# A change to a kernel

A Trainium2 kernel in raw Bass. Each change is traced through the code before it is run; then its result is given, and at the end why.

## The inputs

The reference program's inputs, by name, type and shape:

~~~text
x: float32 [6250, 256]
src: int32 [206250]
dst: int32 [206250]
L0_gnn_W: float32 [3, 256, 256]
L0_gnn_al: float32 [3, 8, 32]
L0_gnn_ar: float32 [3, 8, 32]
L0_gnn_b: float32 [3, 256]
L0_mix_Wqkv: float32 [1536, 256]
L0_mix_Wout: float32 [256, 512]
L0_mix_bout: float32 [256]
L0_ffn_router_w: float32 [8, 256]
L0_ffn_w1: float32 [8, 256, 256]
L0_ffn_b1: float32 [8, 256]
L0_ffn_w2: float32 [8, 256, 256]
L0_ffn_b2: float32 [8, 256]
~~~

## The kernel

This version passes the check below. Parts that the changes do not touch are left out, as marked.

~~~python
import concourse.bass as bass
from concourse import mybir
from contextlib import ExitStack
F32 = mybir.dt.float32
BF16 = mybir.dt.bfloat16
I32 = mybir.dt.int32
U32 = mybir.dt.uint32
ALU = mybir.AluOpType
ACT = mybir.ActivationFunctionType
AX = mybir.AxisListType
P = 128
NODES, FEAT = 6250, 256
EDGES = 2 * 100000 + NODES
HEADS, HD = 8, 32
LAYERS = 3
FC = FEAT // P
# ... lines 17 to 29 stand in the diff
EPS = 1e-5
MH, MD = 8, 64
INNER = MH * MD
PAIRS = INNER // P
EXPERTS = 8
def need(eng, sem, count):
    if not isinstance(count, int) or count > 0:
        eng.wait_ge(sem, count)
def steps(eng, total, unroll, step, tail=0):
# ... lines 39 to 46 left out
def uses(n, slot, slots):
    return (n - slot) // slots
def slot_total(total, slot, slots):
    return (total - 1 - slot) // slots + 1
def heads_of(ap, width):
    return ap.rearrange("p (h k) -> p h k", k=width)
def constants(nc, T):
    with ExitStack() as ctx:
        made = ctx.enter_context(nc.semaphore("const_made"))
        with nc.Block() as block:
            @block.gpsimd
            def _(pool):
                pool.memset(T.ident[:, :], 0.0).then_inc(made, 1)
                pool.wait_ge(made, 1)
                pool.affine_select(out=T.ident[:, :], in_=T.ident[:, :], compare_op=ALU.not_equal, fill=1.0,
                                   base=0, pattern=[[-1, P]], channel_multiplier=1).then_inc(made, 1)
                pool.iota(T.row[:, :], pattern=[[1, P]], base=0, channel_multiplier=0,
# ... lines 64 to 104 stand in the diff
                count = [0]
                def link(ins, name=None):
                    count[0] += 1
                    ins.then_inc(step, 1)
                    dve.wait_ge(step, count[0])
                    if name:
                        done[name] = count[0]
# ... lines 112 to 126 stand in the diff
                link(dve.memset(edge[:, 1:8], 0.0), "edge")
                dve.wait_ge(gathered, 2 * CH * 16)
                link(dve.tensor_copy(src_f[:, :, :], src_v[:, :, :]), "src_f")
                for c in range(CH):
                    link(dve.tensor_scalar(loc[:, c, :], dst_v[:, c, :], win_base[:, c:c + 1], None, ALU.add))
                link(dve.tensor_scalar(inside[:, :, :], loc[:, :, :], 0.0, None, ALU.is_ge))
# ... lines 133 to 140 stand in the diff
                link(dve.tensor_tensor(prev[:, :, :], key[:, :, :], prev[:, :, :], ALU.not_equal))
# ... lines 142 to 175 stand in the diff
                sp.wait_ge(dtab, 16)
# ... lines 177 to 195 stand in the diff
        k[0] += 1
        ins.then_inc(sem, 1)
        dve.wait_ge(sem, k[0])
    link(dve.tensor_copy(T.er3[:, :, 0, :], T.er[:, :, :]))
    link(dve.tensor_tensor(tmp, T.er[:, :, :], T.er3[:, :, 0, :], ALU.subtract))
# ... lines 201 to 203 left out
def weights(nc, T, W, al, ar, wkv_t):
    with ExitStack() as ctx:
        def sb(name, shape, dt=F32):
            return ctx.enter_context(nc.sbuf_tensor(name, shape, dt))
# ... lines 208 to 211 left out
        loaded = ctx.enter_context(nc.semaphore("w_loaded"))
        step = ctx.enter_context(nc.semaphore("w_step"))
        with nc.Block() as block:
            @block.sync
            def _(sp):
                sp.dma_start(w_in[:, :, :, :], W.rearrange("l (c p) n -> p l c n", p=P)).then_inc(loaded, 16)
                for j, a in enumerate((al, ar)):
                    sp.dma_start(a_in[:, j, :, :], a.rearrange("l h d -> l (h d)")[None, :, :]
                                 .to_broadcast([P, LAYERS, FEAT])).then_inc(loaded, 16)
                sp.dma_start(T.wkv[:, :, :], wkv_t.rearrange("(c p) n -> p c n", p=P)).then_inc(loaded, 16)
            @block.vector
            def _(dve):
                n = [0]
                def link(ins):
                    n[0] += 1
                    ins.then_inc(step, 1)
                    dve.wait_ge(step, n[0])
                dve.wait_ge(loaded, 64)
# ... lines 230 to 242 left out
def first_nodes(nc, T, x):
    with ExitStack() as ctx:
        def sb(name, shape, dt=F32):
            return ctx.enter_context(nc.sbuf_tensor(name, shape, dt))
        def sem(name):
            return ctx.enter_context(nc.semaphore(name))
        def ps(name, shape):
            return ctx.enter_context(nc.psum_tensor(name, shape, F32))
        S = 2
# ... lines 252 to 257 left out
        rows = sb("rows", [P, S, ROW])
# ... lines 259 to 267 left out
        row_ps = ps("row_ps", [P, EXT])
# ... lines 269 to 280 left out
                def step(n, u):
                    need(sp, xn_done, n - 1)
                    sp.dma_start(xs[:, u, :], x[bass.ds(n * P, P), :]).then_inc(x_in[u], 16)
# ... lines 284 to 286 left out
                def step(n, u):
                    need(pool, xt_done, n + 1)
                    pool.dma_start(T.xt_d[bass.ds(n * P, P), :], xt[:, u, :, :].rearrange("p c n -> p (c n)")
                                   ).then_inc(xt_stored[u], 16)
                    need(pool, row_out, n + 1)
                    pool.dma_start(T.rows_d[0][bass.ds(n * P, P), :], rows[:, u, :]).then_inc(row_stored[u], 16)
# ... lines 293 to 417 left out
def mix_matrix(nc, T, wq, wo_t):
    with ExitStack() as ctx:
        def sb(name, shape, dt=F32):
            return ctx.enter_context(nc.sbuf_tensor(name, shape, dt))
# ... lines 422 to 427 left out
        loaded, cleared, diag_done, a_done, a_out, g_done, g_out = [
            ctx.enter_context(nc.semaphore("m_" + s)) for s in
            ("loaded", "cleared", "diag", "a", "a_out", "g", "g_out")]
        with nc.Block() as block:
            @block.sync
            def _(sp):
                sp.dma_start(wq_sb[:, :, :], wq.rearrange("(q p) n -> p q n", p=P)).then_inc(loaded, 16)
                sp.dma_start(wo_sb[:, :, :], wo_t.rearrange("(q p) n -> p q n", p=P)).then_inc(loaded, 16)
            @block.vector
            def _(dve):
# ... lines 438 to 450 left out
            def _(pe):
                pe.wait_ge(loaded, 32)
# ... lines 453 to 457 left out
                for c in range(FC):
                    for q in range(PAIRS):
                        t = nc.tensor.matmul(g_ps[c][:, :], wq_sb[:, q, c * P:(c + 1) * P], a_sb[:, q, :],
                                             start=(q == 0), stop=(q == PAIRS - 1))
# ... lines 462 to 492 stand in the diff
        def _(sp):
            def step(n, u):
                need(sp, S.resc_made, N0 + n - GS + 1)
                sp.dma_start(S.loc_row[:, u, :], T.loc_d[bass.ds(n * BE, BE)][None, :].to_broadcast([P, BE])
                             ).then_inc(S.tables[u], 16)
                sp.dma_start(S.flags[:, u, :], T.flag_d[bass.ds(n * BE, BE + 1)][None, :]
                             .to_broadcast([HEADS, BE + 1])).then_inc(S.tables[u], 16)
            steps(sp, NB, GS, step, tail=1)
# ... lines 501 to 522 stand in the diff
                m, b = S.fwd[:, u % 2, :], S.bwd[:, u % 2, :]
                first = isinstance(n, int) and n == 0
                need(dve, S.e_t_ready, N0 + n + 1)
# ... lines 526 to 623 stand in the diff
                t.then_inc(S.er_ready, 1)
# ... lines 625 to 631 stand in the diff
            def turn_maxima(n, u):
                need(pe, S.below_ready, N0 + n)
# ... lines 634 to 688 stand in the diff
        self.drop = sb("drop", [HEADS, 1])
        self.drop_diag = sb("drop_diag", [HEADS, HEADS])
# ... lines 691 to 701 stand in the diff
        self.summed = sem("summed")
        self.hot_t_ready = sem("hot_t_ready")
        self.er_ready = sem("er_ready")
        self.er_summed = sem("er_summed")
        self.pre_ready = sem("pre_ready")
        self.e_ready = sem("e_ready")
        self.e_t_ready = sem("e_t_ready")
# ... lines 709 to 726 stand in the diff
            return ctx.enter_context(nc.sbuf_tensor(f"u{l}_{name}", shape, dt))
        def sem(name):
            return ctx.enter_context(nc.semaphore(f"u{l}_{name}"))
# ... lines 730 to 732 left out
        z = sb("z", [P, 2, FEAT])
        zt = sb("zt", [P, 2, FC, P])
# ... lines 735 to 741 stand in the diff
        stored = [sem("stored0"), sem("stored1")]
        with nc.Block() as block:
            @block.sync
            def _(sp):
                sp.dma_start(b_sb[:, :], bias[l:l + 1, :].to_broadcast([P, FEAT])).then_inc(loaded, 16)
                def step(n, u):
                    need(sp, row_out, n + 1)
                    sp.dma_start(T.rows_d[l + 1][bass.ds(n * P, P), :], rows[:, u, :]).then_inc(stored[u], 16)
                steps(sp, NT, 2, step)
                for u in range(2):
                    sp.wait_ge(stored[u], 16 * slot_total(NT, u, 2))
            @block.vector
            def _(dve):
                dve.wait_ge(loaded, 16)
                def step(n, u):
# ... lines 757 to 762 left out
                    dve.tensor_tensor(heads_of(y[:, u, :], HD), w[:, :, 0:HD],
                                      den[:, u, :].unsqueeze(2).to_broadcast([P, HEADS, HD]), ALU.mult).then_inc(div, 1)
                    need(dve, div, n + 1)
                    dve.tensor_tensor(y[:, u, :], y[:, u, :], b_sb[:, :], ALU.add).then_inc(biased, 1)
# ... lines 767 to 774 left out
            def _(act):
                def step(n, u):
                    need(act, turned, n + 1)
                    need(act, row_done, n - 1)
                    nc.scalar.activation(zt[:, u, :, :].rearrange("p c n -> p (c n)"), zt_ps[u][:, 0:FEAT],
                                         ACT.Copy).then_inc(zt_done, 1)
                    need(act, row_done, n + 1)
                    need(act, stored[u], 16 * uses(n, u, 2))
                    nc.scalar.activation(rows[:, u, :], row_ps[u][:, 0:ROW], ACT.Copy).then_inc(row_out, 1)
                    nc.scalar.activation(T.er_flat[:, bass.ds(n * HEADS, HEADS)], row_ps[u][:, ROW:EXT],
                                         ACT.Copy).then_inc(er_done, 1)
                steps(act, NT, 2, step)
            @block.tensor
            def _(pe):
                def step(n, u):
                    turn(n, u)
                    if not isinstance(n, int) or n > 0:
                        row(n - 1, 1 - u)
                def turn(n, u):
# ... lines 794 to 798 left out
                    t.then_inc(turned, 1)
                def row(n, u):
# ... lines 801 to 809 left out
            def _(pool):
                pool.wait_ge(div, NT)
                pool.memset(T.acc[:, :], 0.0).then_inc(S.acc_cleared, 1)
def feed_forward(nc, T, bias, x, bout, router_t, w1, b1, w2, b2, out):
    with ExitStack() as ctx:
        def sb(name, shape, dt=F32):
            return ctx.enter_context(nc.sbuf_tensor("f_" + name, shape, dt))
        def sem(name):
            return ctx.enter_context(nc.semaphore("f_" + name))
        def ps(name):
            return ctx.enter_context(nc.psum_tensor("f_" + name + "_ps", [P, 512], F32))
        w1_sb = sb("w1", [P, EXPERTS, FC, FEAT])
        w2_sb = sb("w2", [P, EXPERTS, FC, FEAT])
        b1_sb = sb("b1", [P, EXPERTS, FC])
        b2_sb = sb("b2", [EXPERTS, FEAT])
        rt_sb = sb("rt", [P, FC, EXPERTS])
        bias_sb = sb("bias", [P, FEAT])
# ... lines 827 to 855 left out
        stored = [sem("stored0"), sem("stored1")]
        x_in = [sem("x_in0"), sem("x_in1")]
        K = 23
        with nc.Block() as block:
# ... lines 860 to 870 left out
                def step(n, u):
                    need(sp, front, K * (n - 1))
                    sp.dma_start(xin[:, u, :], x[bass.ds(n * P, P), :]).then_inc(x_in[u], 16)
                    sp.dma_start(xt[:, u, :, :].rearrange("p c n -> p (c n)"), T.xt_d[bass.ds(n * P, P), :]
                                 ).then_inc(x_in[u], 16)
# ... lines 876 to 878 left out
                def step(n, u):
                    need(pool, added, EXPERTS * (n + 1))
                    k = NODES - (NT - 1) * P if isinstance(n, int) and n == NT - 1 else P
                    pool.dma_start(out[bass.ds(n * P, k), :], res[0:k, u, :]).then_inc(stored[u], 16)
# ... lines 883 to 889 left out
                    def link(ins, carry=False):
                        k[0] += 1
                        ins.then_inc(front, 1)
                        dve.wait_ge(front, K * n + k[0])
                        if carry:
                            dve.sem_inc(passed, 1)
# ... lines 896 to 949 left out
                def step(n, u):
                    begin(n, u)
                    for e in range(4):
                        expert(n, u, e)
                    if not isinstance(n, int) or n + 1 < NT:
                        before(n + 1, 1 - u)
                    for e in range(4, EXPERTS):
                        expert(n, u, e)
                steps(dve, NT, 2, step, tail=1)
            @block.scalar
            def _(act):
# ... lines 961 to 971 left out
                def expert(n, u, e):
                    k = EXPERTS * n + e
                    for j in range(FC):
# ... lines 975 to 977 left out
                        nc.scalar.activation(hid[:, e % 2, j, :], h_ps[j][:, 0:P], ACT.Gelu,
                                             bias=b1_sb[:, e, j:j + 1]).then_inc(gelu, 1)
                act.wait_ge(loaded, 80)
                before(0, 0)
                def step(n, u):
                    for e in range(4):
                        expert(n, u, e)
                    if not isinstance(n, int) or n + 1 < NT:
                        before(n + 1, 1 - u)
                    for e in range(4, EXPERTS):
                        expert(n, u, e)
                steps(act, NT, 2, step, tail=1)
            @block.tensor
            def _(pe):
                def before(n, u):
# ... lines 993 to 1003 left out
                    t.then_inc(turned, 1)
# ... lines 1005 to 1010 left out
                    nc.tensor.transpose(turn_ps[0:EXPERTS, FEAT:FEAT + P], comb[:, u, :],
                                        T.ident[:, :]).then_inc(comb_turned, 1)
# ... lines 1013 to 1032 left out
                pe.wait_ge(loaded, 80)
                before(0, 0)
                pe.wait_ge(w_in, 32)
                def step(n, u):
# ... lines 1037 to 1041 left out
                    if not isinstance(n, int) or n + 1 < NT:
                        before(n + 1, 1 - u)
                    for e in range(4, EXPERTS):
                        expand(n, u, e)
                        if e > 4:
                            contract(n, u, e - 1)
                    contract(n, u, EXPERTS - 1)
# ... lines 1049 to 1062 stand in the diff
            return ctx.enter_context(nc.sbuf_tensor(name, shape, dt))
# ... lines 1064 to 1080 stand in the diff
            weights(nc, T, W, al, ar, wkv_t)
            first_nodes(nc, T, x)
            mix_matrix(nc, T, wq, wo_t)
        T.acc = sb("acc", [P, NT * ROW])
# ... lines 1085 to 1091 left out
def kernel(x, src, dst, L0_gnn_W, L0_gnn_al, L0_gnn_ar, L0_gnn_b, L0_mix_Wqkv, L0_mix_Wout, L0_mix_bout,
           L0_ffn_router_w, L0_ffn_w1, L0_ffn_b1, L0_ffn_w2, L0_ffn_b2):
    import numpy as np
    import concourse.bacc as bacc
    from concourse.bass_utils import run_bass_kernel_spmd
    def laid(a):
        return np.ascontiguousarray(a)
# ... lines 1099 to 1112 stand in the diff
        "w1": laid(L0_ffn_w1), "b1": laid(L0_ffn_b1), "w2": laid(L0_ffn_w2), "b2": laid(L0_ffn_b2),
    }
    nc = bacc.Bacc("TRN2", target_bir_lowering=False, num_devices=1)
    arrays = {f"in_{k}": a for k, a in ins.items()}
    args = {k: nc.dram_tensor(f"in_{k}", a.shape, mybir.dt.from_np(a.dtype), kind="ExternalInput").ap()
            for k, a in ins.items()}
    out = nc.dram_tensor("out", (NODES, FEAT), F32, kind="ExternalOutput").ap()
    program(nc, out=out, **args)
    r = run_bass_kernel_spmd(nc, [arrays], core_ids=[0])
    return r.results[0]["out"]
~~~

## The check

Each version is built for the chip and then run in the instruction-level simulator with its race detector on. The run must end, and the outputs must be finite and agree with the reference within bounds. A version can fail by a data race, a semaphore race, a deadlock, NaN or inf, wrong values, a read of memory that it has not written, or a refusal by the build. The simulator fills memory that was never written with NaN and refuses most reads of bytes that still belong to an earlier tile.

## Change 1, to the kernel above

~~~diff
--- before.py
+++ after.py
@@ -17,13 +17,13 @@
 NT = -(-NODES // P)
 NODES_PAD = NT * P
 ET = -(-EDGES // P)
-BV = 8
-VISITS = -(-(ET + NT - 1) // BV) * BV
-NB = VISITS // BV
-TILES = VISITS - NT + 1
-CH = -(-VISITS // P)
+BT = 6
+BE = BT * P
+SLOTS = 4
+NB = -(-(-(-ET // BT) + NT - 1) // SLOTS) * SLOTS
+GROUPS = NB - NT + 1
+CH = -(-NB // P)
 VP = CH * P
-BE = BV * P
 ROW = HEADS * (HD + 1)
 EXT = ROW + HEADS
 NEG = -1.0e30
@@ -64,41 +64,42 @@
                           allow_small_or_imprecise_dtypes=True).then_inc(made, 1)
                 pool.iota(T.col[:, :], pattern=[[0, 1]], base=0, channel_multiplier=1,
                           allow_small_or_imprecise_dtypes=True).then_inc(made, 1)
-                pool.wait_ge(made, 4)
-def edge_tables(nc, T, dst_last, src_tiles, dst_tiles):
+                pool.memset(T.one[:, :], 1.0).then_inc(made, 1)
+                pool.wait_ge(made, 5)
+def edge_tables(nc, T, dst_last, src_groups, dst_groups):
     with ExitStack() as ctx:
         def sb(name, shape, dt=F32):
             return ctx.enter_context(nc.sbuf_tensor(name, shape, dt))
         def sem(name):
             return ctx.enter_context(nc.semaphore(name))
-        last = sb("last", [P, TILES], I32)
-        tile_no = sb("tile_no", [P, TILES], I32)
-        path = sb("path", [P, TILES])
-        below = sb("below", [P, TILES])
+        last = sb("last", [P, GROUPS], I32)
+        group_no = sb("group_no", [P, GROUPS], I32)
+        path = sb("path", [P, GROUPS])
+        below = sb("below", [P, GROUPS])
         visit_i = sb("visit_i", [P, CH], I32)
         visit = sb("visit", [P, CH])
-        tile_of = sb("tile_of", [P, CH])
-        tile_idx = sb("tile_idx", [P, CH], I32)
+        group_of = sb("group_of", [P, CH])
+        group_idx = sb("group_idx", [P, CH], I32)
         win_of = sb("win_of", [P, CH])
         win_i = sb("win_i", [P, CH], I32)
         win_base = sb("win_base", [P, CH])
-        src_v = sb("src_v", [P, CH, P], I32)
-        dst_v = sb("dst_v", [P, CH, P], I32)
-        src_f = sb("src_f", [P, CH, P])
-        loc = sb("loc", [P, CH, P])
-        inside = sb("inside", [P, CH, P])
-        locm = sb("locm", [P, CH, P])
-        locb = sb("locb", [P, CH, P], BF16)
-        key = sb("key", [P, CH, P])
-        prev = sb("prev", [P, CH, P])
+        src_v = sb("src_v", [P, CH, BE], I32)
+        dst_v = sb("dst_v", [P, CH, BE], I32)
+        src_f = sb("src_f", [P, CH, BE])
+        loc = sb("loc", [P, CH, BE])
+        inside = sb("inside", [P, CH, BE])
+        locm = sb("locm", [P, CH, BE])
+        locb = sb("locb", [P, CH, BE], BF16)
+        key = sb("key", [P, CH, BE])
+        prev = sb("prev", [P, CH, BE])
         edge = sb("edge", [1, 8])
         banks = [ctx.enter_context(nc.psum_tensor(f"tp{i}", [P, 512], F32)) for i in range(8)]
         loaded, iotas, step, gathered, turned, evacuated, stored, shifted, dtab = map(sem, (
             "tab_loaded", "tab_iotas", "tab_step", "tab_gathered", "tab_turned", "tab_evacuated",
             "tab_stored", "tab_shifted", "tab_dtab"))
-        groups = [(4 * g, min(4, CH - 4 * g)) for g in range(-(-CH // 4))]
-        NG = len(groups)
         done = {}
+        blocks = [(j, c) for j in range(BT) for c in range(CH)]
+        lots = [(w, blocks[i:i + 4]) for w in range(2) for i in range(0, len(blocks), 4)]
         with nc.Block() as block:
             @block.vector
             def _(dve):
@@ -112,15 +113,15 @@
                 dve.wait_ge(loaded, 16)
                 link(dve.tensor_scalar(last[:, :], last[:, :], 7, None, ALU.arith_shift_right))
                 dve.wait_ge(iotas, 2)
-                link(dve.tensor_tensor(path[:, :], last[:, :], tile_no[:, :], ALU.add))
+                link(dve.tensor_tensor(path[:, :], last[:, :], group_no[:, :], ALU.add))
                 link(dve.tensor_copy(visit[:, :], visit_i[:, :]))
                 for c in range(CH):
                     link(dve.tensor_scalar(below[:, :], path[:, :], visit[:, c:c + 1], None, ALU.is_lt, ALU.add,
-                                           accum_out=tile_of[:, c:c + 1]))
-                link(dve.tensor_tensor(win_of[:, :], visit[:, :], tile_of[:, :], ALU.subtract))
-                link(dve.tensor_scalar(tile_of[:, :], tile_of[:, :], float(TILES - 1), None, ALU.min))
+                                           accum_out=group_of[:, c:c + 1]))
+                link(dve.tensor_tensor(win_of[:, :], visit[:, :], group_of[:, :], ALU.subtract))
+                link(dve.tensor_scalar(group_of[:, :], group_of[:, :], float(GROUPS - 1), None, ALU.min))
                 link(dve.tensor_scalar(win_of[:, :], win_of[:, :], float(NT - 1), None, ALU.min))
-                link(dve.tensor_copy(tile_idx[:, :], tile_of[:, :]), "tile_idx")
+                link(dve.tensor_copy(group_idx[:, :], group_of[:, :]), "group_idx")
                 link(dve.tensor_copy(win_i[:, :], win_of[:, :]), "win")
                 link(dve.tensor_scalar(win_base[:, :], win_of[:, :], -float(P), None, ALU.mult))
                 link(dve.memset(edge[:, 0:1], -2.0))
@@ -133,8 +134,8 @@
                 link(dve.scalar_tensor_tensor(inside[:, :, :], loc[:, :, :], float(P - 1), inside[:, :, :],
                                               ALU.is_le, ALU.mult))
                 link(dve.scalar_tensor_tensor(locm[:, :, :], loc[:, :, :], 1.0, inside[:, :, :], ALU.add, ALU.mult))
-                link(dve.tensor_scalar(locm[:, :, :], locm[:, :, :], -1.0, None, ALU.add))
-                link(dve.tensor_copy(locb[:, :, :], locm[:, :, :]), "locm")
+                link(dve.tensor_scalar(locm[:, :, :], locm[:, :, :], -1.0, None, ALU.add), "locm")
+                link(dve.tensor_copy(locb[:, :, :], locm[:, :, :]), "locb")
                 link(dve.scalar_tensor_tensor(key[:, :, :], dst_v[:, :, :], 1.0, inside[:, :, :], ALU.add, ALU.mult))
                 link(dve.tensor_scalar(key[:, :, :], key[:, :, :], -1.0, None, ALU.add), "key")
                 dve.wait_ge(shifted, 16)
@@ -142,34 +143,39 @@
                 link(dve.tensor_scalar(prev[:, :, :], prev[:, :, :], NEG, None, ALU.mult), "flag")
             @block.gpsimd
             def _(pool):
-                pool.iota(tile_no[:, :], pattern=[[1, TILES]], base=0, channel_multiplier=0).then_inc(iotas, 1)
+                pool.iota(group_no[:, :], pattern=[[1, GROUPS]], base=0, channel_multiplier=0).then_inc(iotas, 1)
                 pool.iota(visit_i[:, :], pattern=[[P, CH]], base=0, channel_multiplier=1).then_inc(iotas, 1)
-                pool.wait_ge(step, done["tile_idx"])
+                pool.wait_ge(step, done["group_idx"])
                 for c in range(CH):
-                    for table, rows in ((src_v, src_tiles), (dst_v, dst_tiles)):
+                    for table, rows in ((src_v, src_groups), (dst_v, dst_groups)):
                         pool.indirect_dma_start(
                             table[:, c, :], None, rows,
-                            bass.IndirectOffsetOnAxis(ap=tile_idx[:, c:c + 1].bitcast(U32), axis=0),
+                            bass.IndirectOffsetOnAxis(ap=group_idx[:, c:c + 1].bitcast(U32), axis=0),
                         ).then_inc(gathered, 16)
             @block.tensor
             def _(pe):
-                for table, name, off in ((src_f, "src_f", 0), (locm, "locm", NG)):
-                    pe.wait_ge(step, done[name])
-                    for g, (c0, k) in enumerate(groups):
-                        for j in range(k):
-                            t = nc.tensor.transpose(banks[off + g][:, j * P:(j + 1) * P], table[:, c0 + j, :],
-                                                    T.ident[:, :])
-                        t.then_inc(turned, 1)
+                for i, (w, lot) in enumerate(lots):
+                    pe.wait_ge(step, done["locm" if w else "src_f"])
+                    if i >= 8:
+                        pe.wait_ge(evacuated, 4 * (i - 8) + len(lots[i - 8][1]))
+                    for k, (j, c) in enumerate(lot):
+                        t = nc.tensor.transpose(banks[i % 8][:, k * P:(k + 1) * P],
+                                                (locm if w else src_f)[:, c, j * P:(j + 1) * P], T.ident[:, :])
+                    t.then_inc(turned, 1)
             @block.scalar
             def _(act):
-                for off, out in ((0, T.src_t), (NG, T.loc_t)):
-                    for g, (c0, k) in enumerate(groups):
-                        act.wait_ge(turned, off + g + 1)
-                        nc.scalar.activation(out[:, c0 * P:(c0 + k) * P], banks[off + g][:, 0:k * P],
-                                             ACT.Copy).then_inc(evacuated, 1)
+                for i, (w, lot) in enumerate(lots):
+                    act.wait_ge(turned, i + 1)
+                    for k, (j, c) in enumerate(lot):
+                        out = (T.neg_loc if w else T.src_t)[:, c * P:(c + 1) * P, j]
+                        nc.scalar.activation(out, banks[i % 8][:, k * P:(k + 1) * P], ACT.Copy,
+                                             scale=-1.0 if w else 1.0).then_inc(evacuated, 1)
+                    if len(lot) < 4:
+                        act.sem_inc(evacuated, 4 - len(lot))
             @block.sync
             def _(sp):
-                sp.dma_start(last[:, :], dst_last[None, :].to_broadcast([P, TILES])).then_inc(loaded, 16)
+                by_visit = "(c p e) -> p c e"
+                sp.dma_start(last[:, :], dst_last[None, :].to_broadcast([P, GROUPS])).then_inc(loaded, 16)
                 sp.wait_ge(step, done["win"])
                 with nc.allow_non_contiguous_dma(reason="a table of one word per visit"):
                     sp.dma_start(T.win_d[:].rearrange("(c p) -> p c", p=P), win_i[:, :]).then_inc(dtab, 16)
@@ -177,19 +183,18 @@
                 sp.dma_start(T.win[0:1, :], T.win_d[:][None, :]).then_inc(dtab, 16)
                 sp.wait_ge(step, done["edge"])
                 sp.dma_start(T.key_d[0:1][None, :], edge[0:1, 0:1]).then_inc(stored, 16)
-                sp.dma_start(T.flag_d[VP * P:VP * P + 7][None, :], edge[0:1, 1:8]).then_inc(stored, 16)
-                sp.wait_ge(step, done["locm"])
-                sp.dma_start(T.loc_d[:].rearrange("(c p e) -> p c e", p=P, e=P), locb[:, :, :]).then_inc(stored, 16)
+                sp.dma_start(T.flag_d[VP * BE:VP * BE + 7][None, :], edge[0:1, 1:8]).then_inc(stored, 16)
+                sp.wait_ge(step, done["locb"])
+                sp.dma_start(T.loc_d[:].rearrange(by_visit, p=P, e=BE), locb[:, :, :]).then_inc(stored, 16)
                 sp.wait_ge(step, done["key"])
-                sp.dma_start(T.key_d[1:1 + VP * P].rearrange("(c p e) -> p c e", p=P, e=P),
-                             key[:, :, :]).then_inc(stored, 16)
+                sp.dma_start(T.key_d[1:1 + VP * BE].rearrange(by_visit, p=P, e=BE), key[:, :, :]).then_inc(stored, 16)
                 sp.wait_ge(stored, 64)
-                sp.dma_start(prev[:, :, :], T.key_d[0:VP * P].rearrange("(c p e) -> p c e", p=P, e=P)).then_inc(shifted, 16)
+                sp.dma_start(prev[:, :, :], T.key_d[0:VP * BE].rearrange(by_visit, p=P, e=BE)).then_inc(shifted, 16)
                 sp.wait_ge(step, done["flag"])
-                sp.dma_start(T.flag_d[0:VP * P].rearrange("(c p e) -> p c e", p=P, e=P), prev[:, :, :]).then_inc(stored, 16)
+                sp.dma_start(T.flag_d[0:VP * BE].rearrange(by_visit, p=P, e=BE), prev[:, :, :]).then_inc(stored, 16)
                 sp.wait_ge(stored, 80)
                 sp.wait_ge(dtab, 32)
-                sp.wait_ge(evacuated, 2 * NG)
+                sp.wait_ge(evacuated, 4 * len(lots))
 def split_er(dve, T, tmp, sem, base):
     k = [base]
     def link(ins):
@@ -462,31 +467,30 @@
                     t.then_inc(g_done, 1)
 def edge_pass(nc, T, S, l):
     N0 = l * NB
-    GS = S.slots
+    GS = SLOTS
+    def landed(n, u):
+        return (NB // GS) * l + uses(n, u, GS) + 1
     with nc.Block() as block:
         @block.gpsimd
         def _(pool):
             def fetch_indices(n, u):
-                pool.tensor_copy(S.idx[:, u, :], T.src_t[:, bass.ds(n * BV, BV)]).then_inc(S.idx_ready, 1)
+                if not isinstance(n, int) or landed(n, u) > 1:
+                    need(pool, S.gathered[u], 16 * BT * (landed(n, u) - 1))
+                pool.tensor_copy(S.idx[:, u, :], T.src_t[:, bass.ds(n, 1), :].rearrange("p a j -> p (a j)")
+                                 ).then_inc(S.idx_ready, 1)
             if l == 0:
                 pool.memset(T.acc[:, :], 0.0).then_inc(S.acc_cleared, 1)
             fetch_indices(0, 0)
             def step(n, u):
-                need(pool, S.summed, BV * (N0 + n - GS + 1))
                 if not isinstance(n, int) or n + 1 < NB:
-                    nxt = (u + 1) % GS
-                    if isinstance(n, int) and n + 1 < GS:
-                        if l > 0:
-                            need(pool, S.gathered[nxt], 16 * BV * (NB // GS) * l)
-                    else:
-                        need(pool, S.gathered[nxt], 16 * BV * ((NB // GS) * l + (n + 1 - nxt) // GS))
-                    fetch_indices(n + 1, nxt)
+                    fetch_indices(n + 1, (u + 1) % GS)
+                need(pool, S.summed, N0 + n - GS + 1)
                 need(pool, S.idx_ready, N0 + n + 1)
                 pool.sem_inc(S.issuing, 1)
-                for v in range(BV):
+                for j in range(BT):
                     pool.indirect_dma_start(
-                        S.rows[:, u, v, :], None, T.rows_d[l],
-                        bass.IndirectOffsetOnAxis(ap=S.idx[:, u, v:v + 1].bitcast(U32), axis=0),
+                        S.rows[:, u, j, :], None, T.rows_d[l],
+                        bass.IndirectOffsetOnAxis(ap=S.idx[:, u, j:j + 1].bitcast(U32), axis=0),
                     ).then_inc(S.gathered[u], 16)
             steps(pool, NB, GS, step, tail=1)
         @block.sync
@@ -501,22 +505,22 @@
         @block.vector
         def _(dve):
             def one_hot_t(n, u):
-                need(dve, S.tables[u], 32 * ((NB // GS) * l + (n - u) // GS + 1))
+                need(dve, S.tables[u], 32 * landed(n, u))
                 need(dve, S.er_ready, N0 + n - 1)
                 dve.tensor_scalar(S.hot_t[:, u % 2, :], S.loc_row[:, u, :], T.col[:, 0:1], None,
                                   ALU.is_equal).then_inc(S.hot_t_ready, 1)
             def logits(n, u):
                 e = S.e[:, u % 2, :]
                 need(dve, S.er_ready, N0 + n + 1)
-                dve.tensor_reduce(S.er_e[:, :].rearrange("p (v h) -> p v h", h=HEADS).unsqueeze(3),
-                                  S.er_ps[:, 0:BV * 3 * HEADS].rearrange("p (v k h) -> p v h k", k=3, h=HEADS),
+                dve.tensor_reduce(heads_of(S.er_e[:, :], HEADS).unsqueeze(3),
+                                  S.er_ps[:, 0:BT * 3 * HEADS].rearrange("p (v k h) -> p v h k", k=3, h=HEADS),
                                   AX.X, ALU.add).then_inc(S.er_summed, 1)
                 need(dve, S.er_summed, N0 + n + 1)
-                need(dve, S.gathered[u], 16 * BV * ((NB // GS) * l + (n - u) // GS + 1))
-                need(dve, S.max_t_ready, N0 + n - 1)
+                need(dve, S.gathered[u], 16 * BT * landed(n, u))
+                need(dve, S.below_ready, N0 + n - 1)
                 el = S.rows[:, u, :, :].rearrange("p v (h k) -> p v h k", k=HD + 1)[:, :, :, HD]
-                dve.tensor_tensor(S.pre[:, :].rearrange("p (v h) -> p v h", h=HEADS), el,
-                                  S.er_e[:, :].rearrange("p (v h) -> p v h", h=HEADS), ALU.add).then_inc(S.pre_ready, 1)
+                dve.tensor_tensor(heads_of(S.pre[:, :], HEADS), el, heads_of(S.er_e[:, :], HEADS),
+                                  ALU.add).then_inc(S.pre_ready, 1)
                 need(dve, S.pre_ready, N0 + n + 1)
                 dve.scalar_tensor_tensor(e, S.pre[:, :], 0.2, S.pre[:, :], ALU.mult, ALU.max).then_inc(S.e_ready, 1)
             def maxima(n, u):
@@ -526,98 +530,101 @@
                 carry = S.fwd[:, 1 - u % 2, BE - 1:BE]
                 dve.tensor_tensor_scan(m, S.flags[:, u, 0:BE], S.e_ps[0:HEADS, :], NEG if first else carry,
                                        ALU.add, ALU.max).then_inc(S.fwd_ready, 1)
+                dve.tensor_scalar(S.goes_on[:, :], S.flags[:, u, 0:1], 0.0, None, ALU.is_equal).then_inc(S.flag_read, 1)
+                need(dve, S.resc_ready, N0 + n)
+                dve.tensor_tensor(S.hot0[:, :], T.row[0:HEADS, :], S.loc_row[0:HEADS, u, 0:1].to_broadcast([HEADS, P]),
+                                  ALU.is_equal).then_inc(S.hot0_ready, 1)
                 need(dve, S.fwd_ready, N0 + n + 1)
                 need(dve, S.max_t_ready, N0 + n - 1)
                 dve.tensor_tensor_scan(b[:, ::-1], S.flags[:, u, 1:BE + 1][:, ::-1], m[:, ::-1], NEG,
                                        ALU.add, ALU.max).then_inc(S.bwd_ready, 1)
-                dve.tensor_scalar(S.goes_on[:, :], S.flags[:, u, 0:1], 0.0, None, ALU.is_equal).then_inc(S.flag_read, 1)
-                need(dve, S.resc_ready, N0 + n)
-                dve.tensor_tensor(S.hot0[:, :], T.row[0:HEADS, :], S.loc_row[0:HEADS, u, 0:1].to_broadcast([HEADS, P]),
-                                  ALU.is_equal)
+            def drop_of(n, u):
+                b = S.bwd[:, u % 2, :]
+                first = isinstance(n, int) and n == 0
+                carry = b[:, 0:1] if first else S.fwd[:, 1 - u % 2, BE - 1:BE]
                 need(dve, S.bwd_ready, N0 + n + 1)
-                dve.tensor_tensor(S.drop[:, :], b[:, 0:1] if first else carry, b[:, 0:1],
-                                  ALU.subtract).then_inc(S.drop_ready, 1)
+                dve.tensor_tensor(S.drop[:, :], carry, b[:, 0:1], ALU.subtract).then_inc(S.drop_ready, 1)
                 need(dve, S.drop_ready, N0 + n + 1)
                 need(dve, S.flag_read, N0 + n + 1)
                 dve.tensor_scalar(S.drop_diag[:, :], T.ident[0:HEADS, 0:HEADS], S.drop[:, :], S.goes_on[:, :],
                                   ALU.mult, ALU.mult).then_inc(S.resc_made, 1)
-            def one_hot(n, u):
-                need(dve, S.summed, BV * (N0 + n - 1))
-                dve.tensor_tensor(S.hot[:, u % 2, :, :], T.row[:, :].unsqueeze(1).to_broadcast([P, BV, P]),
-                                  T.loc_t[:, bass.ds(n * BV, BV)].unsqueeze(2).to_broadcast([P, BV, P]),
-                                  ALU.is_equal).then_inc(S.hot_ready, 1)
             def below_max(n, u):
                 need(dve, S.max_t_ready, N0 + n + 1)
+                need(dve, S.exp_done, N0 + n - 1)
+                dve.tensor_tensor(S.below[:, u % 2, :], S.e[:, u % 2, :], S.max_ps[:, 0:BT * HEADS],
+                                  ALU.subtract).then_inc(S.below_ready, 1)
+            def add_up(n, u):
+                d = dve.value_load(T.win[0:1, bass.ds(n, 1)], min_val=0, max_val=NT - 1)
+                w = T.acc[:, bass.ds(d * ROW, ROW)]
                 need(dve, S.resc_exp, N0 + n + 1)
-                need(dve, S.weighted, N0 + n - 1)
-                dve.tensor_tensor(S.below[:, u % 2, :], S.e[:, u % 2, :], S.max_ps[:, 0:BV * HEADS],
-                                  ALU.subtract).then_inc(S.below_ready, 1)
-            def window(d):
-                return T.acc[:, bass.ds(d * ROW, ROW)]
-            def add_up(n, u):
-                for v in range(BV):
-                    d = dve.value_load(T.win[0:1, bass.ds(n * BV + v, 1)], min_val=0, max_val=NT - 1)
-                    need(dve, S.summed, BV * (N0 + n) + v + 1)
-                    need(dve, S.added, (BV + 1) * (N0 + n) + v + 1)
-                    dve.tensor_tensor(window(d), window(d), S.sum_ps[v % 4][:, 0:ROW], ALU.add).then_inc(S.added, 1)
-            def rescale(n, u):
-                d = dve.value_load(T.win[0:1, bass.ds(n * BV, 1)], min_val=0, max_val=NT - 1)
-                need(dve, S.resc_exp, N0 + n + 1)
-                need(dve, S.added, (BV + 1) * (N0 + n))
-                dve.tensor_tensor(heads_of(window(d), HD + 1), heads_of(window(d), HD + 1),
+                need(dve, S.added, 2 * (N0 + n))
+                dve.tensor_tensor(heads_of(w, HD + 1), heads_of(w, HD + 1),
                                   S.resc[:, u % 2, :].unsqueeze(2).to_broadcast([P, HEADS, HD + 1]),
                                   ALU.mult).then_inc(S.added, 1)
+                need(dve, S.summed, N0 + n + 1)
+                need(dve, S.added, 2 * (N0 + n) + 1)
+                dve.tensor_tensor(w, w, S.sum_ps[u % 2][:, 0:ROW], ALU.add).then_inc(S.added, 1)
             def weigh(n, u):
                 need(dve, S.exp_done, N0 + n + 1)
                 r = S.rows[:, u, :, :].rearrange("p v (h k) -> p (v h) k", k=HD + 1)
-                dve.tensor_tensor(r[:, :, 0:HD], r[:, :, 0:HD], r[:, :, HD:HD + 1].to_broadcast([P, BV * HEADS, HD]),
+                dve.tensor_tensor(r[:, :, 0:HD], r[:, :, 0:HD], r[:, :, HD:HD + 1].to_broadcast([P, BT * HEADS, HD]),
                                   ALU.mult).then_inc(S.weighted, 1)
-            if l == 0:
-                dve.wait_ge(S.acc_cleared, 1)
-            else:
-                dve.wait_ge(S.acc_cleared, l + 1)
+            dve.wait_ge(S.acc_cleared, l + 1)
             one_hot_t(0, 0)
             logits(0, 0)
             maxima(0, 0)
+            drop_of(0, 0)
             def step(n, u):
                 more = not isinstance(n, int) or n + 1 < NB
                 nxt = (u + 1) % GS
                 if more:
                     one_hot_t(n + 1, nxt)
-                one_hot(n, u)
                 below_max(n, u)
                 if not isinstance(n, int) or n > 0:
                     add_up(n - 1, (u - 1) % GS)
-                rescale(n, u)
                 if more:
                     logits(n + 1, nxt)
                 weigh(n, u)
                 if more:
                     maxima(n + 1, nxt)
+                    drop_of(n + 1, nxt)
             steps(dve, NB, GS, step, tail=1)
             add_up(NB - 1, GS - 1)
-            dve.wait_ge(S.added, (BV + 1) * (N0 + NB))
+            dve.wait_ge(S.added, 2 * (N0 + NB))
         @block.scalar
         def _(act):
-            def step(n, u):
+            def one_hot(n, u):
+                need(act, S.squares_read, N0 + n)
+                for j in range(BT):
+                    nc.scalar.activation(S.square[:, j, :], T.row[:, :], ACT.Square,
+                                         bias=T.neg_loc[:, bass.ds(n, 1), j]).then_inc(S.squared, 1)
+                need(act, S.squared, BT * (N0 + n + 1))
+                need(act, S.summed, N0 + n - 1)
+                nc.scalar.activation(S.hot[:, u % 2, :, :], S.square[:, :, :], ACT.Relu, scale=-1.0,
+                                     bias=T.one[:, 0:1]).then_inc(S.squares_read, 1)
+            def rescale(n, u):
+                need(act, S.resc_ready, N0 + n + 1)
+                need(act, S.added, 2 * (N0 + n - 2) + 1)
+                nc.scalar.activation(S.resc[:, u % 2, :], S.resc_ps[:, 0:HEADS], ACT.Exp).then_inc(S.resc_exp, 1)
+            def weights_of(n, u):
                 need(act, S.below_ready, N0 + n + 1)
                 w = S.rows[:, u, :, :].rearrange("p v (h k) -> p (v h) k", k=HD + 1)[:, :, HD]
                 nc.scalar.activation(w, S.below[:, u % 2, :], ACT.Exp).then_inc(S.exp_done, 1)
+            rescale(0, 0)
+            one_hot(0, 0)
+            def step(n, u):
+                weights_of(n, u)
                 if not isinstance(n, int) or n + 1 < NB:
+                    one_hot(n + 1, (u + 1) % GS)
                     rescale(n + 1, (u + 1) % GS)
-            def rescale(n, u):
-                need(act, S.max_t_ready, N0 + n + 1)
-                need(act, S.added, (BV + 1) * (N0 + n - 2) + 1)
-                nc.scalar.activation(S.resc[:, u % 2, :], S.resc_ps[:, 64:64 + HEADS], ACT.Exp).then_inc(S.resc_exp, 1)
-            rescale(0, 0)
             steps(act, NB, GS, step, tail=1)
         @block.tensor
         def _(pe):
             def er_by_edge(n, u):
+                d = pe.value_load(T.win[0:1, bass.ds(n, 1)], min_val=0, max_val=NT - 1)
                 need(pe, S.er_summed, N0 + n)
                 need(pe, S.hot_t_ready, N0 + n + 1)
-                for v in range(BV):
-                    d = pe.value_load(T.win[0:1, bass.ds(n * BV + v, 1)], min_val=0, max_val=NT - 1)
+                for v in range(BT):
                     t = nc.tensor.matmul(S.er_ps[:, v * 3 * HEADS:(v + 1) * 3 * HEADS],
                                          S.hot_t[:, u % 2, v * P:(v + 1) * P],
                                          T.er3_flat[:, bass.ds(d * 3 * HEADS, 3 * HEADS)], start=True, stop=True)
@@ -625,7 +632,7 @@
             def turn_logits(n, u):
                 need(pe, S.fwd_ready, N0 + n)
                 need(pe, S.e_ready, N0 + n + 1)
-                for v in range(BV):
+                for v in range(BT):
                     t = nc.tensor.transpose(S.e_ps[0:HEADS, v * P:(v + 1) * P],
                                             S.e[:, u % 2, v * HEADS:(v + 1) * HEADS], T.ident[:, :])
                 t.then_inc(S.e_t_ready, 1)
@@ -634,55 +641,53 @@
                 need(pe, S.resc_exp, N0 + n)
                 need(pe, S.bwd_ready, N0 + n + 1)
                 need(pe, S.resc_made, N0 + n + 1)
-                nc.tensor.matmul(S.resc_ps[:, 64:64 + HEADS], S.hot0[:, :], S.drop_diag[:, :], start=True,
+                nc.tensor.matmul(S.resc_ps[:, 0:HEADS], S.hot0[:, :], S.drop_diag[:, :], start=True,
                                  stop=True).then_inc(S.resc_ready, 1)
-                for v in range(BV):
+                for v in range(BT):
                     t = nc.tensor.transpose(S.max_ps[:, v * HEADS:(v + 1) * HEADS],
                                             S.bwd[:, u % 2, v * P:(v + 1) * P], T.ident[0:HEADS, 0:HEADS])
                 t.then_inc(S.max_t_ready, 1)
-            def sum_up(n, u, v0, v1):
-                if v0 == 0:
-                    need(pe, S.hot_ready, N0 + n + 1)
-                    need(pe, S.weighted, N0 + n + 1)
-                for v in range(v0, v1):
-                    need(pe, S.added, (BV + 1) * (N0 + n) + v - 4 + 2 if v >= 4 else (BV + 1) * (N0 + n - 1) + v + 4 + 2)
-                    nc.tensor.matmul(S.sum_ps[v % 4][:, 0:ROW], S.hot[:, u % 2, v, :], S.rows[:, u, v, :],
-                                     start=True, stop=True).then_inc(S.summed, 1)
+            def sum_up(n, u):
+                need(pe, S.squares_read, N0 + n + 1)
+                need(pe, S.weighted, N0 + n + 1)
+                need(pe, S.added, 2 * (N0 + n - 1))
+                for v in range(BT):
+                    t = nc.tensor.matmul(S.sum_ps[u % 2][:, 0:ROW], S.hot[:, u % 2, v, :], S.rows[:, u, v, :],
+                                         start=(v == 0), stop=(v == BT - 1))
+                t.then_inc(S.summed, 1)
             er_by_edge(0, 0)
             turn_logits(0, 0)
             turn_maxima(0, 0)
             def step(n, u):
                 more = not isinstance(n, int) or n + 1 < NB
-                before = not isinstance(n, int) or n > 0
                 nxt, prv = (u + 1) % GS, (u - 1) % GS
-                if before:
-                    sum_up(n - 1, prv, 0, 4)
                 if more:
                     er_by_edge(n + 1, nxt)
-                if before:
-                    sum_up(n - 1, prv, 4, BV)
                 if more:
                     turn_logits(n + 1, nxt)
+                sum_up(n, u)
+                if more:
                     turn_maxima(n + 1, nxt)
             steps(pe, NB, GS, step, tail=1)
-            sum_up(NB - 1, GS - 1, 0, BV)
 class EdgeBuffers:
     def __init__(self, nc, ctx):
         def sb(name, shape, dt=F32):
             return ctx.enter_context(nc.sbuf_tensor(name, shape, dt))
-        def ps(name, cols):
+        def ps(name, cols=512):
             return ctx.enter_context(nc.psum_tensor(name, [P, cols], F32))
-        self.slots = GS = 4
-        self.idx = sb("idx", [P, GS, BV], I32)
-        self.rows = sb("g_rows", [P, GS, BV, ROW])
-        self.loc_row = sb("loc_row", [P, GS, BE], BF16)
-        self.flags = sb("flags", [HEADS, GS, BE + 1])
+        def sem(name):
+            return ctx.enter_context(nc.semaphore("e_" + name))
+        self.idx = sb("idx", [P, SLOTS, BT], I32)
+        self.rows = sb("g_rows", [P, SLOTS, BT, ROW])
+        self.loc_row = sb("loc_row", [P, SLOTS, BE], BF16)
+        self.flags = sb("flags", [HEADS, SLOTS, BE + 1])
         self.hot_t = sb("hot_t", [P, 2, BE], BF16)
-        self.hot = sb("hot", [P, 2, BV, P])
-        self.er_e = sb("er_e", [P, BV * HEADS])
-        self.pre = sb("pre", [P, BV * HEADS])
-        self.e = sb("e", [P, 2, BV * HEADS])
-        self.below = sb("below_m", [P, 2, BV * HEADS])
+        self.square = sb("square", [P, BT, P])
+        self.hot = sb("hot", [P, 2, BT, P])
+        self.er_e = sb("er_e", [P, BT * HEADS])
+        self.pre = sb("pre", [P, BT * HEADS])
+        self.e = sb("e", [P, 2, BT * HEADS])
+        self.below = sb("below_m", [P, 2, BT * HEADS])
         self.fwd = sb("fwd", [HEADS, 2, BE])
         self.bwd = sb("bwd", [HEADS, 2, BE])
         self.goes_on = sb("goes_on", [HEADS, 1])
@@ -691,11 +696,10 @@
         self.hot0 = sb("hot0", [HEADS, P])
         self.resc = sb("resc", [P, 2, HEADS])
         self.e_ps = ps("e_ps", BE)
-        self.er_ps = ps("er_ps", 512)
-        self.max_ps = self.resc_ps = ps("max_ps", 512)
-        self.sum_ps = [ps(f"sum_ps{i}", 512) for i in range(4)]
-        def sem(name):
-            return ctx.enter_context(nc.semaphore("e_" + name))
+        self.er_ps = ps("er_ps")
+        self.max_ps = ps("max_ps")
+        self.resc_ps = ps("resc_ps")
+        self.sum_ps = [ps(f"sum_ps{i}") for i in range(2)]
         self.acc_cleared = sem("acc_cleared")
         self.idx_ready = sem("idx_ready")
         self.issuing = sem("issuing")
@@ -709,18 +713,20 @@
         self.fwd_ready = sem("fwd_ready")
         self.bwd_ready = sem("bwd_ready")
         self.flag_read = sem("flag_read")
+        self.hot0_ready = sem("hot0_ready")
         self.resc_ready = sem("resc_ready")
         self.drop_ready = sem("drop_ready")
         self.resc_made = sem("resc_made")
-        self.hot_ready = sem("hot_ready")
+        self.squared = sem("squared")
+        self.squares_read = sem("squares_read")
         self.max_t_ready = sem("max_t_ready")
         self.below_ready = sem("below_ready")
         self.weighted = sem("weighted")
         self.exp_done = sem("exp_done")
         self.resc_exp = sem("resc_exp")
         self.added = sem("added")
-        self.gathered = [ctx.enter_context(nc.semaphore(f"e_gathered{u}")) for u in range(GS)]
-        self.tables = [ctx.enter_context(nc.semaphore(f"e_tables{u}")) for u in range(GS)]
+        self.gathered = [sem(f"gathered{u}") for u in range(SLOTS)]
+        self.tables = [sem(f"tables{u}") for u in range(SLOTS)]
 def next_nodes(nc, T, S, l, bias):
     with ExitStack() as ctx:
         def sb(name, shape, dt=F32):
@@ -735,7 +741,7 @@
         rows = sb("rows", [P, 2, ROW])
         tmp = sb("tmp", [P, NT, HEADS])
         zt_ps = [S.sum_ps[0], S.sum_ps[1]]
-        row_ps = [S.sum_ps[2], S.sum_ps[3]]
+        row_ps = [S.er_ps, S.max_ps]
         loaded, den1, den2, div, biased, leaky, turned, zt_done, row_done, row_out, er_done, split = map(sem, (
             "loaded", "den1", "den2", "div", "biased", "leaky", "turned", "zt", "row", "row_out", "er",
             "split"))
@@ -1049,14 +1055,14 @@
                 steps(pe, NT, 2, step, tail=1)
 class Shared:
     pass
-def program(nc, x, src_tiles, dst_tiles, dst_last, W, al, ar, b, wkv_t, wq, wo_t, bout, router_t, w1, b1, w2, b2,
+def program(nc, x, src_groups, dst_groups, dst_last, W, al, ar, b, wkv_t, wq, wo_t, bout, router_t, w1, b1, w2, b2,
             out):
     T = Shared()
     T.rows_d = [nc.dram_tensor(f"rows{l}_d", (NODES_PAD, ROW), F32, kind="Internal").ap() for l in range(LAYERS)]
     T.xt_d = nc.dram_tensor("xt_d", (NODES_PAD, FEAT), F32, kind="Internal").ap()
-    T.loc_d = nc.dram_tensor("loc_d", (VP * P,), BF16, kind="Internal").ap()
-    T.flag_d = nc.dram_tensor("flag_d", (VP * P + 8,), F32, kind="Internal").ap()
-    T.key_d = nc.dram_tensor("key_d", (VP * P + 8,), F32, kind="Internal").ap()
+    T.loc_d = nc.dram_tensor("loc_d", (VP * BE,), BF16, kind="Internal").ap()
+    T.flag_d = nc.dram_tensor("flag_d", (VP * BE + 8,), F32, kind="Internal").ap()
+    T.key_d = nc.dram_tensor("key_d", (VP * BE + 8,), F32, kind="Internal").ap()
     T.win_d = nc.dram_tensor("win_d", (VP,), I32, kind="Internal").ap()
     with ExitStack() as ctx:
         def sb(name, shape, dt=F32):
@@ -1064,17 +1070,18 @@
         T.ident = sb("ident", [P, P])
         T.row = sb("row", [P, P])
         T.col = sb("col", [P, 1])
+        T.one = sb("one", [P, 1])
         T.wext = sb("wext", [P, LAYERS, FC, EXT])
         T.mixw = sb("mixw", [P, FC, FEAT])
         T.er = sb("er", [P, NT, HEADS])
         T.er_flat = T.er[:, :, :].rearrange("p t h -> p (t h)")
         T.er3 = sb("er3", [P, NT, 3, HEADS], BF16)
         T.er3_flat = T.er3[:, :, :, :].rearrange("p t k h -> p (t k h)")
-        T.src_t = sb("src_t", [P, VP], I32)
-        T.loc_t = sb("loc_t", [P, VP])
+        T.src_t = sb("src_t", [P, VP, BT], I32)
+        T.neg_loc = sb("neg_loc", [P, VP, BT])
         T.win = sb("win", [1, VP], I32)
         constants(nc, T)
-        edge_tables(nc, T, dst_last, src_tiles, dst_tiles)
+        edge_tables(nc, T, dst_last, src_groups, dst_groups)
         with ExitStack() as early:
             T.wkv = early.enter_context(nc.sbuf_tensor("wkv", [P, FC, 2 * INNER], F32))
             T.dots = early.enter_context(nc.sbuf_tensor("dots", [P, PAIRS * P], F32))
@@ -1099,14 +1106,14 @@
     x, src, dst = np.asarray(x), np.asarray(src), np.asarray(dst)
     x_pad = np.zeros((NODES_PAD, FEAT), x.dtype)
     x_pad[:NODES] = x
-    src_tiles = np.zeros((TILES * P,), src.dtype)
-    src_tiles[:EDGES] = src
-    dst_tiles = np.full((TILES * P,), NODES_PAD - 1, dst.dtype)
-    dst_tiles[:EDGES] = dst
-    src_tiles, dst_tiles = src_tiles.reshape(TILES, P), dst_tiles.reshape(TILES, P)
+    src_groups = np.zeros((GROUPS * BE,), src.dtype)
+    src_groups[:EDGES] = src
+    dst_groups = np.full((GROUPS * BE,), NODES_PAD - 1, dst.dtype)
+    dst_groups[:EDGES] = dst
+    src_groups, dst_groups = src_groups.reshape(GROUPS, BE), dst_groups.reshape(GROUPS, BE)
     wqkv = np.asarray(L0_mix_Wqkv)
     ins = {
-        "x": x_pad, "src_tiles": src_tiles, "dst_tiles": dst_tiles, "dst_last": laid(dst_tiles[:, P - 1]),
+        "x": x_pad, "src_groups": src_groups, "dst_groups": dst_groups, "dst_last": laid(dst_groups[:, BE - 1]),
         "W": laid(L0_gnn_W), "al": laid(L0_gnn_al), "ar": laid(L0_gnn_ar), "b": laid(L0_gnn_b),
         "wkv_t": laid(wqkv[INNER:].T), "wq": laid(wqkv[:INNER]), "wo_t": laid(np.asarray(L0_mix_Wout).T),
         "bout": laid(L0_mix_bout), "router_t": laid(np.asarray(L0_ffn_router_w).T),
~~~

### Trace

1. The hunks, in order.
- Constants: `BT = 6`, `BE = 768`, `SLOTS = 4`, new `NB`, `GROUPS`, `CH`, `VP`.
- `constants`: `T.one` memset, `made` 5.
- `edge_tables`: group rows of 768, `locb` separated from `"locm"`, `lots` over 8 banks, padded `evacuated`, outputs `T.src_t` and `T.neg_loc`.
- `edge_pass`: one window per step. Pool fetches indices before its `summed` wait. DVE gains `drop_of` and a merged `add_up`. ACT builds `S.hot` through `S.square`. PE accumulates six matmuls in `sum_ps[u % 2]`.
- `EdgeBuffers`: `e_ps` of `BE` columns, separate `resc_ps`, two `sum_ps`.
- `next_nodes`: `row_ps = [S.er_ps, S.max_ps]`.
- `program` and `kernel`: new sizes, `T.one`, group padding.

2. Sizes. NT = 49, ET = 1612, ceil(1612/6) = 269, and 269 + 48 = 317 rounds to NB = 320. GROUPS = 272, CH = 3, VP = 384. The largest `path` is 48 + 271 = 319, so each monotone (group, window) pair gets one visit, and 272 groups cover the 269 needed. `flag_d[n * BE, BE + 1]` for n = 319 ends inside 384·768. Both ends close.

3. `made`: clear, select, row, col and one give 5, the waited value. In `stored`, two edge stores, loc and key give 64, and flag makes 80. `gathered` receives 2·3·16 = 96. `locb` is stored only after `done["locb"]`. All match.

4. Table turning. There are 18 blocks per table, in lots of 4,4,4,4,2, so 10 lots. At i = 8 PE waits `evacuated` ≥ 4 before reusing bank 0; at i = 9 it waits ≥ 8 for bank 1. The total is 16 + 2 + 2 for each w, hence 40 = `4 * len(lots)`. Every (c, j) is written, so neither `src_t` nor `neg_loc` has a hole.

5. Can `act.sem_inc(evacuated, 2)` after lot 4 meet the ≥ 8 wait early? The Trainium skill's PSUM page warns that a sequencer increment may fire before earlier engine work completes. It follows 18 evacuations, and ScalarE's queue is 8 deep and FIFO, so about nine or more have completed when the eighteenth is queued. The wait concerns the first eight. On the chip this is covered narrowly; how the race detector models it is not printed. The final 40 needs every increment. A small doubt remains.

6. One-hot by ACT. `Square(row - loc)` then `Relu(1 - square)` gives 1 at equality and 0 elsewhere. An outside edge has loc = -1, so `neg_loc` = 1 and (row+1)² ≥ 1 gives 0. Bias is a `[P, 1]` SBUF operand. ACT waits `squared` 6(N0+n+1) before reading `S.square`, and `squares_read` N0+n before rewriting it. `S.hot[u % 2]` is rewritten after `summed` N0+n-1, when sum n-2 is finished. This closes.

7. Pool. For n+1 = 4, l = 0, `landed(4, 0)` = 2, so it waits `gathered[0]` ≥ 96, the full count of step 0's six DMAs, before rewriting `idx[0]`. For l = 1, n = 0, landed = 81 and the wait is 7680, which is 80·96. The row slot itself is guarded by `summed` N0+n-3. Fetching before that wait overwrites no row. Closed by `need(pool, S.gathered[u], ...)`.

8. DVE buffers. `e[u % 2]` at n needs `below_ready` N0+n-1, so the step n-2 reader is finished. `below[u % 2]` needs `exp_done` N0+n-1. `bwd` needs `max_t_ready` N0+n-1. `drop_of` reads `fwd[1 - u % 2]` right after `maxima` at the same n, before that half is rewritten at n+1. `drop_diag` and `hot0` follow `resc_ready` N0+n, after the previous matmul. SP reuses flags and loc rows after `resc_made` N0+n-3, which the DVE queue issues after all their reads; VectorE is strict FIFO by the Trainium skill's Tensor engine page.

9. Is `hot0` ordered with PE without a wait on `hot0_ready`? PE waits `bwd_ready` and `resc_made`, both raised by later DVE instructions on that FIFO engine; `resc_made` follows further completion waits. It closes on that queue order.

10. Rescaling. ACT waits `resc_ready` instead of `max_t_ready`, valid since `resc_ps` is its own tensor. PE rewrites it after `resc_exp` N0+n. `resc[u % 2]` is rewritten after `added` ≥ 2(N0+n-2)+1, precisely the multiply of n-2. `add_up` multiplies first, then waits 2(N0+n)+1 and adds the sum. A visit has one window, so one multiply per visit is arithmetically right. If the boundary edges are outside, key -1 may continue, but `loc` = -1 makes `hot0` zero and exp(0) = 1.

11. Accumulation. Six matmuls use `start=(v == 0)` and no other PE write comes between. Before it, `added` 2(N0+n-1) shows sum n-2 has been consumed. In step 319, `add_up(319)` finally makes `added` 2(N0+320), as waited.

12. Deadlock, middle step n = 100, l = 0. DVE issues hot_t(101); PE computes er(101). DVE does below(100) from max(100) made in the previous PE step, then add_up(99) needing `summed` 100, also from that step, then logits(101). PE turns e(101). ACT does exp(100) and hot(101), the latter needing `summed` 100. DVE weighs 100; PE sums 100, needing hot(100) from ACT's step 99. DVE maxima(101) gives `resc_made` 102; PE turn_maxima(101) needs `resc_exp` 101, already given. ACT rescale(101) needs `added` ≥ 199, reached by add_up(99)'s multiply. No cycle. At the start, ACT's `rescale(0,0)` needs the prologue of PE and DVE; at the end the `n + 1 < NB` tests drop matching parts on Pool, DVE, ACT and PE.

13. PSUM. `e_ps` is now 768·4 = 3072 bytes, one and a half banks, and comes first. If tensors were packed unpadded, `er_ps` starts at 3072, `max_ps` 5120, `resc_ps` 7168, `sum_ps0` 9216; 264·4 = 1056 bytes would end at 10272, across 10240, and one matmul may not span banks. If starts are bank-aligned, the count is 2+1+1+1+2 = 7 of 8 banks. The allocator's rounding is not printed. `row_ps` in `first_nodes` has `[P, EXT]`, 1088 bytes, so the passing kernel already asks for a non-bank size, though its neighbours are left out. This stays the main doubt, not a demonstrated failure. Transposes at 128-column steps stay inside banks when `e_ps` is aligned.

14. SBUF. `src_t` and `neg_loc` are 384·6·4 = 9216 bytes each, against 6656. The edge buffers shrink: rows 33792 to 25344, hot 8192 to 6144, with 3072 for `square`. The table phase has big float tables of 9216 bytes each, about 80 KiB. Totals involving hidden allocations cannot be formed.

15. `next_nodes` uses 272 columns of `er_ps` and `max_ps`, each 512 wide, separate from `sum_ps[0]` and `sum_ps[1]`; the deleted `sum_ps[2]` and `[3]` have no printed use left.

16. Weighing. Waits, counts and values agree on every printed path. The riskiest new access is the rewrite of `S.sum_ps[u % 2]`, closed by `need(pe, S.added, 2 * (N0 + n - 1))`. The remaining risks are the allocator's treatment of the 3072-byte `e_ps`, which would surface first in the build, and the `sem_inc` padding in the detector. Neither is shown to fail, so a pass is forecast.

Verdict before the run: it passes the check (chance of passing: 73 in 100).

### Result

The version failed with a semaphore race.

~~~text
SemaphoreRace: PE (I-199) waits for semaphore $106 tab_evacuated >= 4, which can be met by Activation (I-210) (incremented it to 1), Activation (I-211) (incremented it to 2), Activation (I-212) (incremented it to 3), Activation (I-213) (incremented it to 4) and also by Activation (I-210) (incremented it to 1), Activation (I-211) (incremented it to 2), Activation (I-232) (incremented it to 20): on hardware the wait may pass after either.
~~~

## Trying a fix

Step 5's doubt is the fault: I-232 is lot 4's `act.sem_inc(evacuated, 2)`, reaching 20 after eighteen activations, yet dispatched unordered after I-212 and I-213. With I-210 and I-211 it already meets 4. Queue depth is no ordering. Counting the real evacuations, cumulatively in PE and totalled in SP, removes padding.

~~~diff
--- before.py
+++ after.py
@@ -158,5 +158,5 @@
                     pe.wait_ge(step, done["locm" if w else "src_f"])
                     if i >= 8:
-                        pe.wait_ge(evacuated, 4 * (i - 8) + len(lots[i - 8][1]))
+                        pe.wait_ge(evacuated, sum(len(b) for _, b in lots[:i - 7]))
                     for k, (j, c) in enumerate(lot):
                         t = nc.tensor.transpose(banks[i % 8][:, k * P:(k + 1) * P],
@@ -171,6 +171,4 @@
                         nc.scalar.activation(out, banks[i % 8][:, k * P:(k + 1) * P], ACT.Copy,
                                              scale=-1.0 if w else 1.0).then_inc(evacuated, 1)
-                    if len(lot) < 4:
-                        act.sem_inc(evacuated, 4 - len(lot))
             @block.sync
             def _(sp):
@@ -195,5 +193,5 @@
                 sp.wait_ge(stored, 80)
                 sp.wait_ge(dtab, 32)
-                sp.wait_ge(evacuated, 4 * len(lots))
+                sp.wait_ge(evacuated, 2 * len(blocks))
 def split_er(dve, T, tmp, sem, base):
     k = [base]
~~~

Every increment of `evacuated` now belongs to an activation, and later activations on ScalarE are ordered after the counted ones. PE waits for 4 at i = 8 and 8 at i = 9; SP waits for all 36, so neither wait hangs. No memory is added. The risk is a second fault in `edge_pass` or PSUM that this race hid; the printed waits there close, so a pass is likely. Chance of passing: 82 in 100.

The patched version passed the check.

The run confirms that the padding alone caused the reported race and that `edge_pass` and PSUM hid no second fault for the check; the patched version was not run on a chip. The patch cures the fault: each count now comes from an ACTIVATE. It gives up nothing of the change, neither the bank reuse nor an overlap. No other printed `sem_inc` needs the same mend.

## Why change 1 failed

An increment that a wait does not count races when it is ordered neither after the wait nor after the counted increments and can help to reach the threshold in place of one of them. The Trainium skill's PSUM page gives the ground: sequencer increments may precede completion. Before the change no bank was reused and only the total `2 * NG` was awaited.

Chip harm is unclear: by ScalarE's queue depth the first eight evacuations are probably finished, with almost no margin.

The trace in hindsight. Step 5 asked the right question about `act.sem_inc(evacuated, 2)`, cited the dispatch rule, then excused it with "covered narrowly". It took a depth estimate as an ordering and left the checker's model as "a small doubt", which step 16 ranked as not shown to fail. The printed code showed enough: no `act.wait_ge(evacuated, ...)` stands before the padding.

Step 4 recounted the values 4, 8 and 40 correctly but checked only totals, not which increments can make them up. Step 16 then claimed that waits and counts agree on every printed path, which is false for PE's waits on `evacuated`, and named the rewrite of `S.sum_ps[u % 2]` as the riskiest access instead of the reuse of bank 0. Two slips decide nothing: step 11 puts `add_up(319)` in step 319, though the call stands after `steps`, and step 12 credits `maxima(101)` with `resc_made`, which `drop_of(101)` raises.

Step 13's main doubt, the 3072-byte `e_ps`, is also in the patched version, which changes no PSUM allocation, so the build accepts it and the check does not fail on it.

To carry over. When a semaphore takes increments that are not all ordered among themselves, such as an engine's completions and a `sem_inc` padding, list for each intermediate wait every mix of increments that can reach its threshold, counting the padding as able to land before the engine's queued work. An increment that the wait does not count is safe when it is ordered after the wait or after the counted increments. Do not let queue depth stand in for a completion wait.
